# A change to a kernel

A Trainium2 kernel in raw Bass. Each change is traced through the code before it is run; then its result is given, and at the end why.

## The inputs

The reference program's inputs, by name, type and shape:

~~~text
x: float32 [32, 256, 256]
condB_t: float32 [32]
itok_B_34_63: int32 [32]
fside_Bx16xSxS_0: float32 [32, 16, 256, 256]
itok_B_0_7: int32 [32]
condB_dt: float32 [32]
mask_Bx1xSxS_bk0: bool [32, 1, 256, 256]
L0_cond_W1: float32 [128, 512]
L0_cond_b1: float32 [512]
L0_cond_W2: float32 [512, 512]
L0_cond_b2: float32 [512]
L0_cond_Wsc: float32 [512, 256]
L0_cond_bsc: float32 [256]
L0_cond_Wsh: float32 [512, 256]
L0_cond_bsh: float32 [256]
L0_cond_gamma: float32 [256, 256]
L0_cond_beta: float32 [256, 256]
L0_cond_W_in: float32 [256, 256]
L0_cond_b_in: float32 [256]
L0_cond_W_out: float32 [256, 256]
L0_cond_b_out: float32 [256]
L1_cond_W_ada: float32 [256, 512]
L1_cond_b_ada: float32 [512]
L1_cond_Wq: float32 [256, 256]
L1_cond_bq: float32 [256]
L1_cond_Wk: float32 [256, 256]
L1_cond_bk: float32 [256]
L1_cond_Wv: float32 [256, 256]
L1_cond_bv: float32 [256]
L1_cond_Wo: float32 [256, 256]
L1_cond_bo: float32 [256]
L1_cond_W1: float32 [256, 1024]
L1_cond_b1: float32 [1024]
L1_cond_W2: float32 [1024, 256]
L1_cond_b2: float32 [256]
L1_cond_g2: float32 [256]
L1_cond_beta2: float32 [256]
L2_cond_Wi: float32 [8, 256, 1024]
L2_cond_bi: float32 [8, 1024]
L2_cond_Wo: float32 [8, 1024, 256]
L2_cond_bo: float32 [8, 256]
L2_cond_gamma: float32 [8, 256]
L2_cond_beta: float32 [8, 256]
L3_cond_A_grid: float32 [2, 256, 256]
L3_cond_B_grid: float32 [3, 256, 256]
~~~

## The kernel

This version passes the check below. Parts that the changes do not touch are left out, as marked.

~~~python
import math
from contextlib import ExitStack
import concourse.bass as bass
import numpy as np
from concourse import mybir
BATCHES, SEQ, DIM, HEADS, FF, EXPERTS = 32, 256, 256, 16, 1024, 8
NOISE = 128
P = 128
HD = DIM // HEADS
CH = DIM // P
FC = FF // P
HEADS_PER_CHUNK = P // HD
HEADS_PER_GROUP = 4
GROUPS = HEADS // HEADS_PER_GROUP
RING = 3
BIAS_BUFFERS = 2
COEFS = K_MIXED, K_RIGHT, K_LEFT, K_ROW, K_MIDDLE, K_SECOND = range(6)
PARTS = 2
PV_LAG = 2
TWO_PI = 2.0 * math.pi
ROUND = 12582912.0
COND = 4 * CH
def stencil_matrices():
    first = np.zeros((SEQ, SEQ), np.float32)
    second = np.zeros((SEQ, SEQ), np.float32)
    for i in range(1, SEQ - 1):
        first[i, i - 1], first[i, i + 1] = -0.5, 0.5
        second[i, i - 1], second[i, i], second[i, i + 1] = 1.0, -2.0, 1.0
    first[0, :3] = (-1.5, 2.0, -0.5)
    first[-1, -3:] = (0.5, -2.0, 1.5)
    second[0, :4] = (2.0, -5.0, 4.0, -1.0)
    second[-1, -4:] = (-1.0, 4.0, -5.0, 2.0)
    return first, second
def build_program(nc, d, out):
    f32, f32r, i32, u8 = mybir.dt.float32, mybir.dt.float32r, mybir.dt.int32, mybir.dt.uint8
    ALU, ACT, AX = mybir.AluOpType, mybir.ActivationFunctionType, mybir.AxisListType
    PE_, DVE_ = nc.tensor, nc.vector
    ctx = ExitStack()
    with ctx:
        def sb(name, shape, dt=f32):
            return ctx.enter_context(nc.sbuf_tensor(name, [P] + shape, dt))
        def bank(name):
            return ctx.enter_context(nc.psum_tensor(name, [P, CH, DIM], f32))
        def sem(name):
            return ctx.enter_context(nc.semaphore(name))
        w_in, w_out = sb("w_in", [CH, DIM]), sb("w_out", [CH, DIM])
# ... lines 47 to 49 left out
        w_ff1, w_ff2 = sb("w_ff1", [CH, FF]), sb("w_ff2", [FC, DIM])
# ... lines 51 to 57 left out
        cols = sb("cols", [44])
# ... lines 59 to 61 left out
        cond_all, cond = sb("cond_all", [BATCHES, COND]), sb("cond", [COND])
        dt_all, dt = sb("dt_all", [BATCHES]), sb("dt", [1])
        expert = ctx.enter_context(nc.sbuf_tensor("expert", [1, BATCHES], i32))
        B_OUT, B_V, B_O, B_FF2 = range(4)
        C_BIN, C_BK, C_G2, C_BETA2, C_BQ, C_FF1 = 0, 2, 4, 6, 8, 10
        C_B1, C_B2, C_BSC, C_BSH, C_ADA = 18, 22, 26, 28, 30
        C_FREQ0, C_FREQ1, C_EVEN, C_ODD, C_PHASE = 34, 35, 36, 37, 38
        NEG_HALF = 0
        xT, mask_u8 = sb("xT", [CH, SEQ]), sb("mask_u8", [CH, SEQ], u8)
        bias = sb("bias", [BIAS_BUFFERS, HEADS_PER_GROUP, CH, SEQ])
        stat6, stat2, stat4 = sb("stat6", [CH, 6]), sb("stat2", [CH, 2]), sb("stat4", [4])
        varA, rstdA = sb("varA", [CH]), sb("rstdA", [CH])
        half_w, gate = sb("half_w", [CH, SEQ]), sb("gate", [CH, SEQ])
        h1 = sb("h1", [CH, SEQ])
# ... lines 76 to 78 left out
        x1T, x1T_kept_sb = sb("x1T", [CH, SEQ]), half_w
# ... lines 80 to 84 left out
        statB6, statB2 = sb("statB6", [CH, 6]), sb("statB2", [CH, 2])
        varB, rstdB = sb("varB", [CH]), sb("rstdB", [CH])
        x2_bias, xn2, hT = sb("x2_bias", [CH, DIM]), sb("xn2", [CH, DIM]), sb("hT", [CH, SEQ])
        hidden = sb("hidden", [FC, SEQ])
        x2, x3, x3_bias, x3T = gate, xn2, x2_bias, hT
        y = sb("y", [CH, DIM])
        f, field = y, x3
        q_parts, k_parts = sb("q_parts", [PARTS, CH, SEQ], f32r), sb("k_parts", [PARTS, CH, SEQ], f32r)
        prod = sb("prod", [3, CH, DIM])
        diff = sb("diff", [2, CH, DIM])
        edge = sb("edge", [2, CH, 2, 4])
        res = sb("res", [CH, DIM])
        S = [bank("S0"), bank("S1")]
        T = [bank("T0"), bank("T1")]
        C = bank("C")
        G = [bank("G0"), bank("G1")]
        F = bank("F")
# ... lines 102 to 111 left out
        t_i = ctx.enter_context(nc.sbuf_tensor("t_i", [P, BATCHES], i32))
# ... lines 113 to 125 left out
        with nc.Block() as block:
            @block.sync
            def _(sp):
                sp.dma_start(cols[:, :], d["cols"]).then_inc(cond_loaded, 16)
                sp.dma_start(t_f[:, 0, :], d["condB_t"].rearrange("(a n) -> a n", a=1).to_broadcast([P, BATCHES])).then_inc(cond_loaded, 16)
                sp.dma_start(t_i[:, :], d["itok_B_34_63"].rearrange("(a n) -> a n", a=1).to_broadcast([P, BATCHES])).then_inc(cond_loaded, 16)
                sp.dma_start(dt_all[:, :], d["condB_dt"].rearrange("(a n) -> a n", a=1).to_broadcast([P, BATCHES])).then_inc(cond_loaded, 16)
                sp.dma_start(s_w1, d["L0_cond_W1"]).then_inc(cond_loaded, 16)
                sp.dma_start(s_select, d["select"]).then_inc(select_loaded, 16)
                for dst, name in stage_loads:
                    sp.dma_start(dst, d[name].rearrange("(c p) n -> p c n", p=P)).then_inc(cond_loaded, 16)
                for a in range(2):
                    sp.dma_start(grids[:, a, :, :], d["L3_cond_A_grid"][a, :, :].rearrange("(c p) n -> p c n", p=P)).then_inc(cond_loaded, 16)
                for a in range(3):
                    sp.dma_start(grids[:, 2 + a, :, :], d["L3_cond_B_grid"][a, :, :].rearrange("(c p) n -> p c n", p=P)).then_inc(cond_loaded, 16)
                sp.dma_start(w_q[:, :, :], d["L1_cond_Wq"].rearrange("(c p) n -> p c n", p=P)).then_inc(w_q_loaded, 16)
                for dst, name in weight_loads:
                    sp.dma_start(dst[:, :, :], d[name].rearrange("(c p) n -> p c n", p=P)).then_inc(weights_loaded, 16)
                for a, name in enumerate(("L0_cond_b_out", "L1_cond_bv", "L1_cond_bo", "L1_cond_b2")):
                    sp.dma_start(rows[:, a, :], d[name].rearrange("(a n) -> a n", a=1).to_broadcast([P, DIM])).then_inc(weights_loaded, 16)
                sp.dma_start(expert[:, :], d["itok_B_0_7"].rearrange("(a n) -> a n", a=1)).then_inc(expert_loaded, 16)
                sp.wait_ge(expert_loaded, 16)
                sp.wait_ge(weights_loaded, 16 * (len(weight_loads) + 4))
            @block.gpsimd
            def _(pool):
                pool.memset(ident[:, :], 0.0).then_inc(ident_zeroed, 1)
                pool.memset(mean_w[:, :], 1.0 / P).then_inc(tables_made, 1)
                pool.memset(consts[:, 0:4], -0.5).then_inc(ex1_free, 1)
                pool.memset(consts[:, 4:8], -0.5).then_inc(ex2_free, 1)
                pool.memset(consts[:, 8:16], -0.5).then_inc(ex_small_free, 1)
                pool.memset(edge_coef[:, :, :, :, :], 0.0).then_inc(edges_cleared, 1)
                pool.memset(v_band[:, :, :].bitcast(f32), 0.0).then_inc(band_cleared, 1)
                pool.wait_ge(ident_zeroed, 1)
                pool.affine_select(out=ident[:, :], in_=ident[:, :], compare_op=ALU.not_equal, fill=1.0,
                                   base=0, pattern=[[-1, P]], channel_multiplier=1).then_inc(tables_made, 1)
            @block.vector
            def _(dve):
# ... lines 163 to 221 left out
                N = DIM
# ... lines 223 to 235 left out
            def _(act):
                act.wait_ge(angles_ready, 1)
                act.activation(emb[:, 0:3, :], ang[:, 12:15, :], ACT.Sin).then_inc(sines_ready, 1)
                act.wait_ge(select_loaded, 16)
                act.activation(select[:, :, :, :].rearrange("p a i n -> p (a i n)"), s_select, ACT.Copy)
                act.wait_ge(silu_half, 1)
                act.activation(emb[:, 5:7, :], emb[:, 3:5, :], ACT.Tanh).then_inc(silu_tanh, 1)
                act.wait_ge(silu_half, 2)
                act.activation(hid[:, 4:8, :], hid[:, 0:4, :], ACT.Tanh).then_inc(silu_tanh, 1)
            @block.tensor
            def _(pe):
                pe.wait_ge(cond_loaded, 16 * 14)
                pe.wait_ge(emb_ready, 1)
                for c in range(4):
                    last = pe.matmul(G[0][:, 0, c * BATCHES:(c + 1) * BATCHES], s_w1[:, c * P:(c + 1) * P], emb[:, 0, :], start=True, stop=True)
                last.then_inc(mlp_mm, 1)
                for c in range(4):
                    for k in range(2):
                        pe.matmul(F[:, 1, c * BATCHES:(c + 1) * BATCHES], s_ada[:, k, c * P:(c + 1) * P], emb[:, 1 + k, :], start=k == 0, stop=k == 1)
                pe.wait_ge(mlp_act, 1)
                for c in range(4):
                    for k in range(4):
                        last = pe.matmul(G[1][:, 0, c * BATCHES:(c + 1) * BATCHES], s_w2[:, k, c * P:(c + 1) * P], hid[:, 8 + k, :], start=k == 0, stop=k == 3)
                last.then_inc(mlp_mm, 1)
                pe.wait_ge(mlp_act, 2)
                for w, base in ((s_wsc, 0), (s_wsh, 2)):
                    for c in range(2):
                        for k in range(4):
                            last = pe.matmul(F[:, 0, (base + c) * BATCHES:(base + c + 1) * BATCHES], w[:, k, c * P:(c + 1) * P], hid[:, 12 + k, :], start=k == 0, stop=k == 3)
                last.then_inc(mlp_mm, 1)
        xT_loaded, x_loaded, mask_loaded = sem("xT_loaded"), sem("x_loaded"), sem("mask_loaded")
# ... lines 267 to 269 left out
        bias_free = [sem(f"bias_free{g}") for g in range(GROUPS)]
        stored = sem("stored")
        momentsA1_ready, momentsA2_ready, act1_ready, act2_ready, xn_ready, xn2_ready, x3_ready = (sem(n) for n in (
            "momentsA1_ready", "momentsA2_ready", "act1_ready", "act2_ready", "xn_ready", "xn2_ready", "x3_ready"))
        q_parts_ready, k_parts_ready, v_read, v_band_ready, k_stacked, probsT_ready, attnT_ready, expert_read = (sem(n) for n in (
            "q_parts_ready", "k_parts_ready", "v_read", "v_band_ready", "k_stacked", "probsT_ready", "attnT_ready", "expert_read"))
        probs_ready = sem("probs_ready")
        hT_ready, ff1_ready, x1T_ready, x3T_ready, q_stacked, ex_hidden_ready = (sem(n) for n in (
            "hT_ready", "ff1_ready", "x1T_ready", "x3T_ready", "q_stacked", "ex_hidden_ready"))
        stats1_done, stats2_done, proj_done, mm2_done, ff2_done, v_done = (sem(n) for n in (
            "stats1_done", "stats2_done", "proj_done", "mm2_done", "ff2_done", "v_done"))
        scores_done, k_select_done, attnT_done, ex2_done, stencil_done = (sem(n) for n in (
            "scores_done", "k_select_done", "attnT_done", "ex2_done", "stencil_done"))
        probsT_done, mm1_done, hT_done, ff1_done, x1T_done, x3T_done, qk_done, q_select_done, ex1_done = (sem(n) for n in (
            "probsT_done", "mm1_done", "hT_done", "ff1_done", "x1T_done", "x3T_done", "qk_done", "q_select_done", "ex1_done"))
# ... lines 285 to 288 left out
        varA_ready, rstdA_ready, varB_ready, rstdB_ready, varY_ready, rstdY_ready, x_bias_ready, x2_bias_ready = (sem(n) for n in (
            "varA_ready", "rstdA_ready", "varB_ready", "rstdB_ready", "varY_ready", "rstdY_ready", "x_bias_ready", "x2_bias_ready"))
        bias_masked, x3_for_bias, x3_bias_ready, y_ready, f_ready, edges_ready, terms_ready = (sem(n) for n in (
            "bias_masked", "x3_for_bias", "x3_bias_ready", "y_ready", "f_ready", "edges_ready", "terms_ready"))
        inner_ready, x1T_kept = sem("inner_ready"), sem("x1T_kept")
        AHEAD = 2
        LATER = HEADS - AHEAD
        def settle(eng, counts):
            for s, n in counts:
                eng.sem_inc(s, -n)
        def sync_body(sp, front, attention, tail):
            used = []
            def reuse(s):
                sp.wait_ge(s, 1)
                used.append(s)
            def chunked(src, b):
                return d[src][bass.ds(b, 1), :, :].rearrange("a (c p) n -> p (a c) n", p=P)
            def load_bias(b, g, free):
                if free is not None:
                    reuse(bias_free[free])
                src = d["fside"][bass.ds(b, 1), g, :, :].rearrange("a p (h c n) -> p (a h) c n", h=HEADS_PER_GROUP, c=CH)
                sp.dma_start(bias[:, g % BIAS_BUFFERS, :, :, :], src).then_inc(bias_loaded[g], 16)
            later = not (isinstance(front, int) and front == 0)
            if front is not None:
                if later:
                    reuse(xT_free)
                sp.dma_start(xT[:, :, :], chunked("xT", front)).then_inc(xT_loaded, 16)
                if later:
                    reuse(x_free)
# ... lines 318 to 344 left out
        def transposes(pe, dst, src):
            for c in range(CH):
                for r in range(CH):
                    last = pe.transpose(dst[:, c, r * P:(r + 1) * P], src[:, r, c * P:(c + 1) * P], ident[:, :])
            return last
        def feature_major(pe, dst, w, srcT):
            for c in range(CH):
                for k in range(CH):
                    last = pe.matmul(dst[:, c, :], w[:, k, c * P:(c + 1) * P], srcT[:, k, :], start=k == 0, stop=k == CH - 1)
            return last
        def row_major(pe, dst, srcT, w, r, chunks):
            for k in range(chunks):
                last = pe.matmul(dst[:, r, :], srcT[:, k, r * P:(r + 1) * P], w[:, k, :], start=k == 0, stop=k == chunks - 1)
            return last
        def tensor_body(pe, front, attention, tail):
            def hidden_layer(w, srcT, done, read, groups):
                for j in groups:
                    if j >= 2:
                        pe.wait_ge(read, j - 1)
                    for u in range(CH):
                        c = CH * j + u
                        for k in range(CH):
                            last = pe.matmul(G[(j + 1) % 2][:, u, :], w[:, k, c * P:(c + 1) * P], srcT[:, k, :], start=k == 0, stop=k == CH - 1)
                    last.then_inc(done, 1)
            def scores(h):
                part = P // 2 * (h % 2)
                for r in range(CH):
                    last = pe.matmul(S[h % 2][:, r, :], q_stack[part:part + P // 2, h // 2, r * P:(r + 1) * P],
                                     k_stack[part:part + P // 2, h // 2, :], start=True, stop=True)
                last.then_inc(scores_done, 1)
            def values(h):
                g, j = h // HEADS_PER_GROUP, h % HEADS_PER_GROUP
                pe.wait_ge(probsT_ready, h + 1)
                if j == 0 and g > 0:
                    pe.wait_ge(attnT_ready, g)
                at = P * h + 32 * (HEADS_PER_GROUP - 1 - j)
                for k in range(CH):
                    for part in (1, 0):
                        first, final = k == 0 and part == 1, k == CH - 1 and part == 0
                        last = pe.matmul(C[:, g % 2, :], v_band[:, k, at:at + P], probsT[:, part, h % RING, k, :],
                                         start=first and j == 0, stop=final and j == HEADS_PER_GROUP - 1)
                if j == HEADS_PER_GROUP - 1:
                    last.then_inc(attnT_done, 1)
            def stack(dst, parts, patterns, i):
                for c in range(CH):
                    for a in range(PARTS):
                        last = pe.matmul(dst[:, c, :], select[:, patterns[a], i, :], parts[:, a, c, :], start=a == 0, stop=a == 1)
                return last
            for h in range(HEADS):
                if h == HEADS - 2 and front:
                    settle(pe, [(s, 1) for s in (momentsA1_ready, act1_ready, momentsA2_ready, act2_ready, xn_ready, x1T_ready, q_parts_ready)])
                if h == HEADS - 2 and tail:
                    settle(pe, [(s, 1) for s in (xn2_ready, hT_ready, x3_ready, x3T_ready)] + ([(expert_read, 1)] if front else [])
                           + [(ff1_ready, 4), (ex1_loaded, 16), (ex2_loaded, 16), (ex_hidden_ready, 4)])
                if attention:
                    pe.wait_ge(probs_ready, h + 1)
                    transposes(pe, T[h % 2], probs[:, h % RING, :, :]).then_inc(probsT_done, 1)
                    if h + AHEAD < HEADS:
                        scores(h + AHEAD)
                    if h >= PV_LAG:
                        values(h - PV_LAG)
                if h == 0 and tail:
                    pe.wait_ge(xn2_ready, 1)
                    transposes(pe, G[0], xn2).then_inc(hT_done, 1)
                if h == 1 and front:
                    pe.wait_ge(momentsA1_ready, 1)
                    pe.matmul(F[:, 0, 0:2], mean_w[:, :], stat4[:, 0:2], start=True, stop=True).then_inc(stats1_done, 1)
                if h == 1 and tail:
                    pe.wait_ge(hT_ready, 1)
                    hidden_layer(w_ff1, hT, ff1_done, ff1_ready, (0, 1))
                if h == 2 and tail:
                    hidden_layer(w_ff1, hT, ff1_done, ff1_ready, (2, 3))
                if h == 3 and tail:
                    pe.wait_ge(ff1_ready, 4)
                    row_major(pe, G[1], hidden, w_ff2, 0, FC)
                if h == 4 and front:
                    pe.wait_ge(act1_ready, 1)
                    feature_major(pe, F, w_in, gate).then_inc(mm1_done, 1)
                if h == 5 and front:
                    pe.wait_ge(momentsA2_ready, 1)
                    pe.matmul(F[:, 0, 0:2], mean_w[:, :], stat4[:, 2:4], start=True, stop=True).then_inc(stats2_done, 1)
                if h == 5 and tail:
                    row_major(pe, G[1], hidden, w_ff2, 1, FC).then_inc(ff2_done, 1)
                if h == 6 and front:
                    pe.wait_ge(act2_ready, 1)
                    for r in range(CH):
                        last = row_major(pe, F, gate, w_out, r, CH)
                    last.then_inc(mm2_done, 1)
                if h == 6 and tail:
                    pe.wait_ge(x3_ready, 1)
                    transposes(pe, G[0], x3).then_inc(x3T_done, 1)
                if h == 7 and tail:
                    pe.wait_ge(x3T_ready, 1)
                    pe.wait_ge(ex1_loaded, 16)
                    hidden_layer(w_ex1, x3T, ex1_done, ex_hidden_ready, (0, 1))
                if h == 8 and tail:
                    hidden_layer(w_ex1, x3T, ex1_done, ex_hidden_ready, (2, 3))
                if h == 9 and tail:
                    pe.wait_ge(ex2_loaded, 16)
                    pe.wait_ge(ex_hidden_ready, 4)
                    row_major(pe, G[1], hidden, w_ex2, 0, FC)
                if h == 9 and front:
                    pe.wait_ge(xn_ready, 1)
                    transposes(pe, F, x0).then_inc(x1T_done, 1)
                if h == 10 and front:
                    pe.wait_ge(x1T_ready, 1)
                    feature_major(pe, F, w_q, x1T).then_inc(qk_done, 1)
                if h == 11 and tail:
                    row_major(pe, G[1], hidden, w_ex2, 1, FC).then_inc(ex2_done, 1)
                if h == 12 and front:
                    pe.wait_ge(q_parts_ready, 1)
# ... lines 456 to 458 left out
                if h == 13 and front:
                    if tail:
                        pe.wait_ge(expert_read, 1)
                    feature_major(pe, G[1], w_k, x1T).then_inc(qk_done, 1)
                if h >= HEADS - 2 and front:
                    stack(S[h % 2], q_parts, (0, 1), h % 2).then_inc(q_select_done, 1)
# ... lines 465 to 510 left out
        def v_places(r, part):
            lo = P - 32 + HD * part
            return v_band[:, r, :].rearrange("p (h x) -> p h x", x=P)[:, 0:HEADS, lo:lo + HD]
        def v_heads(src, r):
            return src[:, r, :].rearrange("p (h e) -> p h e", e=HD)
        def scalar_body(act, front, attention, tail):
            def affine(dst, src, scale, shift):
                for c in range(CH):
                    last = act.activation(dst[:, c, :], src[:, c, :], ACT.Identity,
                                          bias=shift[:, c:c + 1], scale=scale[:, c:c + 1] if scale is not None else 1.0)
                return last
            def softmax(h, k):
                for r in range(CH):
                    act.wait_ge(logits_ready, CH * k + r + 1)
                    p = probs[:, h % RING, r, :]
                    last = act.activation(p, p, ACT.Exp, scale=-1.0, bias=neg_max[:, h % 2, r, h:h + 1], accum_out=denom[:, r, h:h + 1])
                last.then_inc(exp_done, 1)
                if h % HEADS_PER_GROUP == HEADS_PER_GROUP - 1:
                    act.drain().then_inc(bias_free[h // HEADS_PER_GROUP], 1)
            def query_stack(i):
                act.wait_ge(q_select_done, i + 1)
                act.activation(q_stack[:, i::4, :], S[i % 2][:, :, :], ACT.Copy).then_inc(q_stacked, 1)
            def qk_high(parts, src, bias_cols, k):
                act.wait_ge(qk_done, k)
                affine(parts[:, 0, :, :], src, None, bias_cols).then_inc(qk_high_ready, 1)
            for h in range(HEADS):
                if h == HEADS - 2 and front:
                    settle(act, [(half_ready, 2), (mm1_done, 1), (x1T_done, 1), (qk_done, 2)] + ([(x1T_kept, 1)] if attention else []))
                if h == HEADS - 2 and tail is not None:
                    settle(act, [(hT_done, 1), (ff1_done, 4), (x3T_done, 1), (ex_cols_loaded, 16), (ex1_done, 4)])
                if attention:
                    act.wait_ge(probsT_done, h + 1)
                    act.activation(probsT[:, 0, h % RING, :, :], T[h % 2][:, :, :], ACT.Copy).then_inc(probsT_high_ready, 1)
                    if h + AHEAD < HEADS:
                        softmax(h + AHEAD, h)
                if h == 0 and tail is not None:
                    act.wait_ge(hT_done, 1)
                    affine(hT, G[0], cols[:, C_G2:C_G2 + CH], cols[:, C_BETA2:C_BETA2 + CH]).then_inc(hT_ready, 1)
                if h == 1 and tail is not None:
                    for j in range(4):
                        act.wait_ge(ff1_done, j + 1)
                        for u in range(CH):
                            c = CH * j + u
                            last = act.activation(hidden[:, c, :], G[(j + 1) % 2][:, u, :], ACT.Gelu_apprx_sigmoid, bias=cols[:, C_FF1 + c:C_FF1 + c + 1])
                        last.then_inc(ff1_ready, 1)
                if h == 2 and front:
                    act.wait_ge(half_ready, 1)
                    act.activation(gate[:, :, :], half_w[:, :, :], ACT.Tanh).then_inc(tanh_ready, 1)
                if h == 4 and front:
                    act.wait_ge(mm1_done, 1)
                    affine(h1, F, None, cols[:, C_BIN:C_BIN + CH]).then_inc(h1_ready, 1)
                if h == 5 and front:
                    act.wait_ge(half_ready, 2)
                    act.activation(gate[:, :, :], half_w[:, :, :], ACT.Tanh).then_inc(tanh_ready, 1)
                if h == 6 and tail is not None:
                    act.wait_ge(x3T_done, 1)
                    act.activation(x3T[:, :, :], G[0][:, :, :], ACT.Copy).then_inc(x3T_ready, 1)
                if h == 7 and tail is not None:
                    act.wait_ge(ex_cols_loaded, 16)
# ... lines 570 to 577 left out
                if h == 9 and front:
                    act.wait_ge(x1T_done, 1)
                    if attention:
                        act.wait_ge(x1T_kept, 1)
                    affine(x1T, F, cond[:, 4:4 + CH], cond[:, 6:6 + CH]).then_inc(x1T_ready, 1)
                    act.drain().then_inc(x_free, 1)
                if h == 10 and front:
# ... lines 585 to 598 left out
            if tail is not None:
                act.wait_ge(res_ready, 1)
                act.dma_start(out[bass.ds(tail, 1), :, :].rearrange("a (c p) n -> p (a c) n", p=P), res[:, :, :]).then_inc(stored, 16)
            heads = (LATER if attention else 0) + (AHEAD if front else 0)
            counts = [(logits_ready, CH * heads)] if front or attention else []
# ... lines 604 to 613 left out
        def vector_body(dve, front, attention, tail, first_store):
            def layer_moments(src, s6, s2, var, eps):
                for r in range(CH):
                    dve.bn_stats(out=s6[:, r, :], in_=src[:, r, :])
                dve.drain()
                for r in range(CH):
                    dve.bn_aggr(out=s2[:, r, :], in_=s6[:, r, :])
                dve.drain()
                return dve.tensor_scalar(var[:, :], s2[:, :, 1], eps, None, ALU.add)
            def normalise(dst, src, s2, rstd):
                for r in range(CH):
                    last = dve.tensor_scalar(dst[:, r, :], src[:, r, :], s2[:, r, 0:1], rstd[:, r:r + 1], ALU.subtract, ALU.mult)
                return last
            def partition_moments(src, k):
                dve.bn_stats(out=stat6[:, 0, :], in_=src[:, :, :].rearrange("p c n -> p (c n)"))
                dve.drain()
                dve.bn_aggr(out=stat2[:, 0, :], in_=stat6[:, 0, :])
                dve.drain()
                dve.tensor_copy(stat4[:, 2 * k:2 * k + 1], stat2[:, 0, 0:1])
                dve.scalar_tensor_tensor(out=stat4[:, 2 * k + 1:2 * k + 2], in0=stat2[:, 0, 0:1], scalar=stat2[:, 0, 0:1], in1=stat2[:, 0, 1:2],
                                         op0=ALU.mult, op1=ALU.add)
                return dve.drain()
            def global_variance():
                dve.tensor_copy(stat2[:, 1, :], F[:, 0, 0:2])
                dve.drain()
                dve.scalar_tensor_tensor(out=varA[:, 1:2], in0=stat2[:, 1, 0:1], scalar=stat2[:, 1, 0:1], in1=stat2[:, 1, 1:2],
                                         op0=ALU.mult, op1=ALU.subtract)
                dve.drain()
                return dve.tensor_scalar(varA[:, 0:1], varA[:, 1:2], -1.0, 1e-5, ALU.mult, ALU.add)
            def silu_argument(src, free):
                ins = dve.scalar_tensor_tensor(out=h1[:, :, :], in0=src[:, :, :], scalar=stat2[:, 1, 0:1], in1=gammaT[:, :, :],
                                               op0=ALU.subtract, op1=ALU.mult)
                if free is not None:
                    ins.then_inc(free, 1)
                dve.drain()
                dve.scalar_tensor_tensor(out=h1[:, :, :], in0=h1[:, :, :], scalar=rstdA[:, 0:1], in1=betaT[:, :, :], op0=ALU.mult, op1=ALU.add)
                dve.drain()
                for c in range(CH):
                    last = dve.tensor_scalar(half_w[:, c, :], h1[:, c, :], cond[:, c:c + 1], cond[:, 2 + c:3 + c], ALU.mult, ALU.add)
                return last
            def silu_product():
                return dve.scalar_tensor_tensor(out=gate[:, :, :], in0=gate[:, :, :], scalar=1.0, in1=half_w[:, :, :], op0=ALU.add, op1=ALU.mult)
            def logits(h, k):
                dve.wait_ge(scores_done, k + 1)
                dve.wait_ge(bias_masked, k + 1)
                for r in range(CH):
                    dve.tensor_tensor_reduce(out=probs[:, h % RING, r, :], in0=S[h % 2][:, r, :],
                                             in1=bias[:, h // HEADS_PER_GROUP % BIAS_BUFFERS, h % HEADS_PER_GROUP, r, :], scale=1.0, scalar=3.0e38,
                                             op0=ALU.add, op1=ALU.min, accum_out=neg_max[:, h % 2, r, h:h + 1]).then_inc(logits_ready, 1)
            def softmax_division(h, k):
                dve.wait_ge(exp_done, k + 1)
                dve.reciprocal(inv[:, :, h:h + 1], denom[:, :, h:h + 1])
                dve.drain()
                for r in range(CH):
                    p = probs[:, h % RING, r, :]
                    last = dve.tensor_scalar(p, p, inv[:, r, h:h + 1], None, ALU.mult)
                last.then_inc(probs_ready, 1)
            def group_output(g):
                dve.wait_ge(attnT_done, g + 1)
                dve.tensor_copy(attnT[:, g, :], C[:, g % 2, :]).then_inc(attnT_ready, 1)
            def qk_low(parts, src, bias_cols, k):
                dve.wait_ge(qk_high_ready, k)
                for c in range(CH):
                    last = dve.scalar_tensor_tensor(out=parts[:, 1, c, :], in0=src[:, c, :], scalar=bias_cols[:, c:c + 1], in1=parts[:, 0, c, :],
                                                    op0=ALU.add, op1=ALU.subtract)
                return last
            for h in range(HEADS):
# ... lines 681 to 689 left out
                    dve.tensor_tensor(out=probsT[:, 1, h % RING, :, :], in0=T[h % 2][:, :, :], in1=probsT[:, 0, h % RING, :, :], op=ALU.subtract)\
                        .then_inc(probsT_ready, 1)
                    if h + AHEAD < HEADS:
                        softmax_division(h + AHEAD, h)
                    if h % HEADS_PER_GROUP == PV_LAG - 1 and h >= HEADS_PER_GROUP:
                        group_output(h // HEADS_PER_GROUP - 1)
                if h == 1 and front is not None:
                    dve.wait_ge(stats1_done, 1)
                    global_variance().then_inc(varA_ready, 1)
                if h == 1 and front is not None:
                    dve.wait_ge(rstdA_ready, 1)
                    silu_argument(xT, xT_free).then_inc(half_ready, 1)
                if h == 2 and front is not None:
                    dve.wait_ge(tanh_ready, 1)
                    silu_product().then_inc(act1_ready, 1)
                if h == 4 and front is not None:
                    dve.wait_ge(h1_ready, 1)
                    partition_moments(h1, 1).then_inc(momentsA2_ready, 1)
                if h == 5 and front is not None:
                    dve.wait_ge(stats2_done, 1)
                    global_variance().then_inc(varA_ready, 1)
                    dve.wait_ge(rstdA_ready, 2)
                    silu_argument(h1, None).then_inc(half_ready, 1)
                    dve.wait_ge(tanh_ready, 2)
                    silu_product().then_inc(act2_ready, 1)
                if h == 5 and tail is not None:
                    dve.wait_ge(ff2_done, 1)
                    dve.wait_ge(x2_bias_ready, 1)
                    dve.tensor_tensor(out=x3[:, :, :], in0=G[1][:, :, :], in1=x2_bias[:, :, :], op=ALU.add).then_inc(x3_ready, 1)
                    dve.drain().then_inc(x3_for_bias, 1)
                if h == 6 and front is not None:
                    dve.wait_ge(mm2_done, 1)
                    dve.wait_ge(x_bias_ready, 1)
                    dve.tensor_tensor(out=x0[:, :, :], in0=F[:, :, :], in1=x_bias[:, :, :], op=ALU.add)
                    dve.drain()
                    layer_moments(x0, stat6, stat2, varA, 1e-5).then_inc(varA_ready, 1)
                if h == 7 and front is not None:
                    dve.wait_ge(rstdA_ready, 3)
                    normalise(x0, x0, stat2, rstdA).then_inc(xn_ready, 1)
                if h == 10 and front is not None:
                    qk_low(q_parts, F, q_cols, 1).then_inc(q_parts_ready, 1)
                if h == 11 and tail is not None:
                    dve.wait_ge(ex2_done, 1)
# ... lines 733 to 735 left out
                    if front is not None:
                        d_.then_inc(expert_read, 1)
                    layer_moments(y, statB6, statB2, varB, 1e-12).then_inc(varY_ready, 1)
                if h == 12 and tail is not None:
                    dve.wait_ge(rstdY_ready, 1)
                    normalise(y, y, statB2, rstdB).then_inc(y_ready, 1)
                if h == 12 and front is not None:
                    dve.wait_ge(v_done, 1)
                    dve.tensor_tensor(out=v[:, :, :], in0=F[:, :, :], in1=rows[:, B_V:B_V + 1, :].to_broadcast([P, CH, DIM]), op=ALU.add)\
                        .then_inc(v_read, 1)
                if h == 13 and front is not None:
                    qk_low(k_parts, G[1], cols[:, C_BK:C_BK + CH], 2).then_inc(k_parts_ready, 1)
                if h == 13 and tail is not None:
                    dve.wait_ge(f_ready, 1)
# ... lines 750 to 773 left out
            if attention:
                dve.wait_ge(proj_done, 1)
                dve.tensor_tensor(out=x2[:, :, :], in0=G[1][:, :, :], in1=rows[:, B_O:B_O + 1, :].to_broadcast([P, CH, DIM]), op=ALU.add)
                dve.drain()
                layer_moments(x2, statB6, statB2, varB, 1e-5).then_inc(varB_ready, 1)
                if front is not None:
                    dve.wait_ge(v_high_ready, 1)
                    for r in range(CH):
                        last = dve.tensor_tensor(out=v_places(r, 1), in0=v_heads(v, r), in1=v_places(r, 0), op=ALU.subtract)
                    last.then_inc(v_band_ready, 1)
            if tail is not None:
                dve.tensor_copy(dt[:, :], dt_all[:, bass.ds(tail, 1)])
                dve.drain()
                dve.wait_ge(terms_ready, 1)
                dve.scalar_tensor_tensor(out=field[:, :, :], in0=diff[:, 1, :, :], scalar=dt[:, 0:1], in1=f[:, :, :], op0=ALU.mult, op1=ALU.add)
                dve.drain()
                dve.wait_ge(stencil_done, 1)
                if not first_store:
                    dve.wait_ge(stored, 16)
                dve.scalar_tensor_tensor(out=res[:, :, :], in0=G[0][:, :, :], scalar=dt[:, 0:1], in1=field[:, :, :], op0=ALU.mult, op1=ALU.add)
                dve.drain()
                dve.tensor_scalar(res[:, :, :], res[:, :, :], 0.0, None, ALU.max).then_inc(res_ready, 1)
            if attention:
                dve.wait_ge(rstdB_ready, 1)
                normalise(xn2, x2, statB2, rstdB).then_inc(xn2_ready, 1)
            counts = [(s, (LATER if attention else 0) + (AHEAD if front is not None else 0)) for s in (scores_done, bias_masked, exp_done)] \
                if attention or front is not None else []
            if front is not None:
                counts += [(k_select_done, 4), (v_high_ready, 1)]
            if attention:
                counts += [(probsT_high_ready, HEADS), (attnT_done, GROUPS), (proj_done, 1), (rstdB_ready, 1)]
            if tail is not None:
                counts += [(terms_ready, 1), (stencil_done, 1)]
                if not first_store:
                    counts += [(stored, 16)]
            settle(dve, counts)
        def vector_iteration(dve, front, attention, tail, first_store):
            if front is not None:
                dve.tensor_copy(cond[:, :], cond_all[:, bass.ds(front, 1), :].rearrange("p a n -> p (a n)"))
                dve.wait_ge(xT_loaded, 16)
                dve.bn_stats(out=stat6[:, 0, :], in_=xT[:, :, :].rearrange("p c n -> p (c n)"))
                dve.drain()
                dve.bn_aggr(out=stat2[:, 0, :], in_=stat6[:, 0, :])
                dve.drain()
                dve.tensor_copy(stat4[:, 0:1], stat2[:, 0, 0:1])
                dve.scalar_tensor_tensor(out=stat4[:, 1:2], in0=stat2[:, 0, 0:1], scalar=stat2[:, 0, 0:1], in1=stat2[:, 0, 1:2],
                                         op0=ALU.mult, op1=ALU.add)
                dve.drain().then_inc(momentsA1_ready, 1)
            vector_body(dve, front, attention, tail, first_store)
        def pool_body(pool, front, attention, tail):
            def rsqrt(var, rstd, n):
                return pool.tensor_tensor(out=rstd[:, 0:n], in0=var[:, 0:n], in1=consts[:, NEG_HALF:NEG_HALF + n], op=ALU.pow)
            def mask_bias(heads):
                for h in heads:
                    if h % HEADS_PER_GROUP == 0:
                        pool.wait_ge(bias_loaded[h // HEADS_PER_GROUP], 16)
                    t = bias[:, h // HEADS_PER_GROUP % BIAS_BUFFERS, h % HEADS_PER_GROUP, :, :]
                    pool.tensor_tensor(out=t, in0=mask_far[:, :, :], in1=t, op=ALU.subtract).then_inc(bias_masked, 1)
            def product(slot, k):
                return pool.tensor_tensor(out=prod[:, slot, :, :], in0=coef[:, k, :, :], in1=f[:, :, :], op=ALU.mult)
            def add_row(dst, src, row):
                return pool.tensor_tensor(out=dst[:, :, :], in0=src[:, :, :], in1=row.to_broadcast([P, CH, DIM]), op=ALU.add)
            for h in range(HEADS):
# ... lines 837 to 839 left out
                if h == 1 and front:
                    pool.wait_ge(varA_ready, 1)
                    rsqrt(varA, rstdA, 1).then_inc(rstdA_ready, 1)
                if h == 3 and front:
                    pool.wait_ge(x_loaded, 16)
                    add_row(x_bias, x, rows[:, B_OUT:B_OUT + 1, :]).then_inc(x_bias_ready, 1)
                if h == 5 and front:
                    pool.wait_ge(varA_ready, 2)
                    rsqrt(varA, rstdA, 1).then_inc(rstdA_ready, 1)
                if h == 5 and tail:
                    pool.wait_ge(x3_for_bias, 1)
                    pool.wait_ge(ex_rows_loaded, 16)
                    add_row(x3_bias, x3, ex_rows[:, 0:1, :]).then_inc(x3_bias_ready, 1)
                if h == 6 and front:
                    pool.wait_ge(varA_ready, 3)
                    rsqrt(varA, rstdA, CH).then_inc(rstdA_ready, 1)
                if h == 7 and attention:
                    pool.tensor_copy(x1T_kept_sb[:, :, :], x1T[:, :, :]).then_inc(x1T_kept, 1)
                if h == 11 and front:
                    pool.wait_ge(mask_loaded, 16)
                    pool.drain()
                    pool.tensor_scalar(mask_far[:, :, :], mask_u8[:, :, :], 1.0e38, 1.0, ALU.mult, ALU.mult).then_inc(mask_free, 1)
                    pool.drain()
                if h == 11 and tail:
                    pool.wait_ge(varY_ready, 1)
                    rsqrt(varB, rstdB, CH).then_inc(rstdY_ready, 1)
                if h == 12 and tail:
                    pool.wait_ge(y_ready, 1)
# ... lines 868 to 892 left out
            if attention:
                pool.wait_ge(varB_ready, 1)
                rsqrt(varB, rstdB, CH).then_inc(rstdB_ready, 1)
                add_row(x2_bias, x2, rows[:, B_FF2:B_FF2 + 1, :]).then_inc(x2_bias_ready, 1)
            if front:
                mask_bias(range(2, HEADS_PER_GROUP))
# ... lines 899 to 905 left out
            settle(pool, counts)
        def program(eng, body, **first):
            body(eng, 0, None, None)
            body(eng, 1, 0, None)
            body(eng, 2, 1, 0, **first)
            with eng.Fori(2, BATCHES - 1) as i:
                body(eng, i + 1, i, i - 1)
            body(eng, None, BATCHES - 1, BATCHES - 2)
            body(eng, None, None, BATCHES - 1)
        def flags(body):
            return lambda eng, front, attention, tail: body(eng, front is not None, attention is not None, tail is not None)
        with nc.Block() as block:
            @block.sync
            def _(sp):
                program(sp, sync_body)
            @block.tensor
            def _(pe):
                program(pe, flags(tensor_body))
            @block.scalar
            def _(act):
                program(act, lambda eng, f_, a_, t_: scalar_body(eng, f_ is not None, a_ is not None, t_))
            @block.vector
            def _(dve):
                program(dve, lambda eng, f_, a_, t_, first_store=False: vector_iteration(eng, f_, a_ is not None, t_, first_store),
                        first_store=True)
                dve.wait_ge(stored, 16)
            @block.gpsimd
            def _(pool):
                program(pool, flags(pool_body))
def columns(v):
    return np.asarray(v).reshape(-1, P).T
def kernel(**inputs):
# ... lines 938 to 958 left out
    cols = np.concatenate([columns(g[n]) for n in (
        "L0_cond_b_in", "L1_cond_bk", "L1_cond_g2", "L1_cond_beta2", "L1_cond_bq", "L1_cond_b1", "L0_cond_b1", "L0_cond_b2",
        "L0_cond_bsc", "L0_cond_bsh", "L1_cond_b_ada")] + [tables], axis=1)
# ... lines 962 to 978 left out
    for n, a in arrays.items():
        a = np.ascontiguousarray(a)
        sent[f"in_{n}"] = a
        d[n] = nc.dram_tensor(f"in_{n}", a.shape, _mybir.dt.from_np(a.dtype), kind="ExternalInput").ap()
    out = nc.dram_tensor("out", (BATCHES, SEQ, DIM), _mybir.dt.float32, kind="ExternalOutput").ap()
# ... lines 984 to 987 left out
~~~

## The check

Each version is built for the chip and then run in the instruction-level simulator with its race detector on. The run must end, and the outputs must be finite and agree with the reference within bounds. A version can fail by a data race, a semaphore race, a deadlock, NaN or inf, wrong values, a read of memory that it has not written, or a refusal by the build. The simulator fills memory that was never written with NaN and refuses most reads of bytes that still belong to an earlier tile.

## Change 1, to the kernel above

~~~diff
--- before.py
+++ after.py
@@ -88,7 +88,7 @@
         hidden = sb("hidden", [FC, SEQ])
         x2, x3, x3_bias, x3T = gate, xn2, x2_bias, hT
         y = sb("y", [CH, DIM])
-        f, field = y, x3
+        f, field = y, h1
         q_parts, k_parts = sb("q_parts", [PARTS, CH, SEQ], f32r), sb("k_parts", [PARTS, CH, SEQ], f32r)
         prod = sb("prod", [3, CH, DIM])
         diff = sb("diff", [2, CH, DIM])
@@ -273,7 +273,7 @@
             "momentsA1_ready", "momentsA2_ready", "act1_ready", "act2_ready", "xn_ready", "xn2_ready", "x3_ready"))
         q_parts_ready, k_parts_ready, v_read, v_band_ready, k_stacked, probsT_ready, attnT_ready, expert_read = (sem(n) for n in (
             "q_parts_ready", "k_parts_ready", "v_read", "v_band_ready", "k_stacked", "probsT_ready", "attnT_ready", "expert_read"))
-        probs_ready = sem("probs_ready")
+        probs_ready, field_read = sem("probs_ready"), sem("field_read")
         hT_ready, ff1_ready, x1T_ready, x3T_ready, q_stacked, ex_hidden_ready = (sem(n) for n in (
             "hT_ready", "ff1_ready", "x1T_ready", "x3T_ready", "q_stacked", "ex_hidden_ready"))
         stats1_done, stats2_done, proj_done, mm2_done, ff2_done, v_done = (sem(n) for n in (
@@ -394,7 +394,7 @@
                 if h == HEADS - 2 and front:
                     settle(pe, [(s, 1) for s in (momentsA1_ready, act1_ready, momentsA2_ready, act2_ready, xn_ready, x1T_ready, q_parts_ready)])
                 if h == HEADS - 2 and tail:
-                    settle(pe, [(s, 1) for s in (xn2_ready, hT_ready, x3_ready, x3T_ready)] + ([(expert_read, 1)] if front else [])
+                    settle(pe, ([] if front else [(field_read, 1)]) + [(s, 1) for s in (xn2_ready, hT_ready, x3_ready, x3T_ready)] + ([(expert_read, 1)] if front else [])
                            + [(ff1_ready, 4), (ex1_loaded, 16), (ex2_loaded, 16), (ex_hidden_ready, 4)])
                 if attention:
                     pe.wait_ge(probs_ready, h + 1)
@@ -405,11 +405,13 @@
                         values(h - PV_LAG)
                 if h == 0 and tail:
                     pe.wait_ge(xn2_ready, 1)
-                    transposes(pe, G[0], xn2).then_inc(hT_done, 1)
+                    transposes(pe, G[1], xn2).then_inc(hT_done, 1)
                 if h == 1 and front:
                     pe.wait_ge(momentsA1_ready, 1)
                     pe.matmul(F[:, 0, 0:2], mean_w[:, :], stat4[:, 0:2], start=True, stop=True).then_inc(stats1_done, 1)
                 if h == 1 and tail:
+                    if not front:
+                        pe.wait_ge(field_read, 1)
                     pe.wait_ge(hT_ready, 1)
                     hidden_layer(w_ff1, hT, ff1_done, ff1_ready, (0, 1))
                 if h == 2 and tail:
@@ -420,16 +422,11 @@
                 if h == 4 and front:
                     pe.wait_ge(act1_ready, 1)
                     feature_major(pe, F, w_in, gate).then_inc(mm1_done, 1)
+                if h == 5 and tail:
+                    row_major(pe, G[1], hidden, w_ff2, 1, FC).then_inc(ff2_done, 1)
                 if h == 5 and front:
                     pe.wait_ge(momentsA2_ready, 1)
                     pe.matmul(F[:, 0, 0:2], mean_w[:, :], stat4[:, 2:4], start=True, stop=True).then_inc(stats2_done, 1)
-                if h == 5 and tail:
-                    row_major(pe, G[1], hidden, w_ff2, 1, FC).then_inc(ff2_done, 1)
-                if h == 6 and front:
-                    pe.wait_ge(act2_ready, 1)
-                    for r in range(CH):
-                        last = row_major(pe, F, gate, w_out, r, CH)
-                    last.then_inc(mm2_done, 1)
                 if h == 6 and tail:
                     pe.wait_ge(x3_ready, 1)
                     transposes(pe, G[0], x3).then_inc(x3T_done, 1)
@@ -437,6 +434,11 @@
                     pe.wait_ge(x3T_ready, 1)
                     pe.wait_ge(ex1_loaded, 16)
                     hidden_layer(w_ex1, x3T, ex1_done, ex_hidden_ready, (0, 1))
+                if h == 7 and front:
+                    pe.wait_ge(act2_ready, 1)
+                    for r in range(CH):
+                        last = row_major(pe, F, gate, w_out, r, CH)
+                    last.then_inc(mm2_done, 1)
                 if h == 8 and tail:
                     hidden_layer(w_ex1, x3T, ex1_done, ex_hidden_ready, (2, 3))
                 if h == 9 and tail:
@@ -541,11 +543,11 @@
                 if attention:
                     act.wait_ge(probsT_done, h + 1)
                     act.activation(probsT[:, 0, h % RING, :, :], T[h % 2][:, :, :], ACT.Copy).then_inc(probsT_high_ready, 1)
-                    if h + AHEAD < HEADS:
-                        softmax(h + AHEAD, h)
                 if h == 0 and tail is not None:
                     act.wait_ge(hT_done, 1)
-                    affine(hT, G[0], cols[:, C_G2:C_G2 + CH], cols[:, C_BETA2:C_BETA2 + CH]).then_inc(hT_ready, 1)
+                    affine(hT, G[1], cols[:, C_G2:C_G2 + CH], cols[:, C_BETA2:C_BETA2 + CH]).then_inc(hT_ready, 1)
+                if attention and h + AHEAD < HEADS:
+                    softmax(h + AHEAD, h)
                 if h == 1 and tail is not None:
                     for j in range(4):
                         act.wait_ge(ff1_done, j + 1)
@@ -693,6 +695,19 @@
                         softmax_division(h + AHEAD, h)
                     if h % HEADS_PER_GROUP == PV_LAG - 1 and h >= HEADS_PER_GROUP:
                         group_output(h // HEADS_PER_GROUP - 1)
+                if h == 1 and front is None:
+                    dve.drain().then_inc(field_read, 1)
+                if h == 1 and front is not None:
+                    dve.tensor_copy(cond[:, :], cond_all[:, bass.ds(front, 1), :].rearrange("p a n -> p (a n)"))
+                    dve.wait_ge(xT_loaded, 16)
+                    dve.bn_stats(out=stat6[:, 0, :], in_=xT[:, :, :].rearrange("p c n -> p (c n)"))
+                    dve.drain()
+                    dve.bn_aggr(out=stat2[:, 0, :], in_=stat6[:, 0, :])
+                    dve.drain()
+                    dve.tensor_copy(stat4[:, 0:1], stat2[:, 0, 0:1])
+                    dve.scalar_tensor_tensor(out=stat4[:, 1:2], in0=stat2[:, 0, 0:1], scalar=stat2[:, 0, 0:1], in1=stat2[:, 0, 1:2],
+                                             op0=ALU.mult, op1=ALU.add)
+                    dve.drain().then_inc(momentsA1_ready, 1)
                 if h == 1 and front is not None:
                     dve.wait_ge(stats1_done, 1)
                     global_variance().then_inc(varA_ready, 1)
@@ -705,6 +720,11 @@
                 if h == 4 and front is not None:
                     dve.wait_ge(h1_ready, 1)
                     partition_moments(h1, 1).then_inc(momentsA2_ready, 1)
+                if h == 5 and tail is not None:
+                    dve.wait_ge(ff2_done, 1)
+                    dve.wait_ge(x2_bias_ready, 1)
+                    dve.tensor_tensor(out=x3[:, :, :], in0=G[1][:, :, :], in1=x2_bias[:, :, :], op=ALU.add).then_inc(x3_ready, 1)
+                    dve.drain().then_inc(x3_for_bias, 1)
                 if h == 5 and front is not None:
                     dve.wait_ge(stats2_done, 1)
                     global_variance().then_inc(varA_ready, 1)
@@ -712,18 +732,13 @@
                     silu_argument(h1, None).then_inc(half_ready, 1)
                     dve.wait_ge(tanh_ready, 2)
                     silu_product().then_inc(act2_ready, 1)
-                if h == 5 and tail is not None:
-                    dve.wait_ge(ff2_done, 1)
-                    dve.wait_ge(x2_bias_ready, 1)
-                    dve.tensor_tensor(out=x3[:, :, :], in0=G[1][:, :, :], in1=x2_bias[:, :, :], op=ALU.add).then_inc(x3_ready, 1)
-                    dve.drain().then_inc(x3_for_bias, 1)
-                if h == 6 and front is not None:
+                if h == 7 and front is not None:
                     dve.wait_ge(mm2_done, 1)
                     dve.wait_ge(x_bias_ready, 1)
                     dve.tensor_tensor(out=x0[:, :, :], in0=F[:, :, :], in1=x_bias[:, :, :], op=ALU.add)
                     dve.drain()
                     layer_moments(x0, stat6, stat2, varA, 1e-5).then_inc(varA_ready, 1)
-                if h == 7 and front is not None:
+                if h == 8 and front is not None:
                     dve.wait_ge(rstdA_ready, 3)
                     normalise(x0, x0, stat2, rstdA).then_inc(xn_ready, 1)
                 if h == 10 and front is not None:
@@ -781,6 +796,9 @@
                     for r in range(CH):
                         last = dve.tensor_tensor(out=v_places(r, 1), in0=v_heads(v, r), in1=v_places(r, 0), op=ALU.subtract)
                     last.then_inc(v_band_ready, 1)
+            if attention:
+                dve.wait_ge(rstdB_ready, 1)
+                normalise(xn2, x2, statB2, rstdB).then_inc(xn2_ready, 1)
             if tail is not None:
                 dve.tensor_copy(dt[:, :], dt_all[:, bass.ds(tail, 1)])
                 dve.drain()
@@ -793,9 +811,6 @@
                 dve.scalar_tensor_tensor(out=res[:, :, :], in0=G[0][:, :, :], scalar=dt[:, 0:1], in1=field[:, :, :], op0=ALU.mult, op1=ALU.add)
                 dve.drain()
                 dve.tensor_scalar(res[:, :, :], res[:, :, :], 0.0, None, ALU.max).then_inc(res_ready, 1)
-            if attention:
-                dve.wait_ge(rstdB_ready, 1)
-                normalise(xn2, x2, statB2, rstdB).then_inc(xn2_ready, 1)
             counts = [(s, (LATER if attention else 0) + (AHEAD if front is not None else 0)) for s in (scores_done, bias_masked, exp_done)] \
                 if attention or front is not None else []
             if front is not None:
@@ -807,19 +822,6 @@
                 if not first_store:
                     counts += [(stored, 16)]
             settle(dve, counts)
-        def vector_iteration(dve, front, attention, tail, first_store):
-            if front is not None:
-                dve.tensor_copy(cond[:, :], cond_all[:, bass.ds(front, 1), :].rearrange("p a n -> p (a n)"))
-                dve.wait_ge(xT_loaded, 16)
-                dve.bn_stats(out=stat6[:, 0, :], in_=xT[:, :, :].rearrange("p c n -> p (c n)"))
-                dve.drain()
-                dve.bn_aggr(out=stat2[:, 0, :], in_=stat6[:, 0, :])
-                dve.drain()
-                dve.tensor_copy(stat4[:, 0:1], stat2[:, 0, 0:1])
-                dve.scalar_tensor_tensor(out=stat4[:, 1:2], in0=stat2[:, 0, 0:1], scalar=stat2[:, 0, 0:1], in1=stat2[:, 0, 1:2],
-                                         op0=ALU.mult, op1=ALU.add)
-                dve.drain().then_inc(momentsA1_ready, 1)
-            vector_body(dve, front, attention, tail, first_store)
         def pool_body(pool, front, attention, tail):
             def rsqrt(var, rstd, n):
                 return pool.tensor_tensor(out=rstd[:, 0:n], in0=var[:, 0:n], in1=consts[:, NEG_HALF:NEG_HALF + n], op=ALU.pow)
@@ -843,14 +845,14 @@
                 if h == 3 and front:
                     pool.wait_ge(x_loaded, 16)
                     add_row(x_bias, x, rows[:, B_OUT:B_OUT + 1, :]).then_inc(x_bias_ready, 1)
-                if h == 5 and front:
-                    pool.wait_ge(varA_ready, 2)
-                    rsqrt(varA, rstdA, 1).then_inc(rstdA_ready, 1)
                 if h == 5 and tail:
                     pool.wait_ge(x3_for_bias, 1)
                     pool.wait_ge(ex_rows_loaded, 16)
                     add_row(x3_bias, x3, ex_rows[:, 0:1, :]).then_inc(x3_bias_ready, 1)
-                if h == 6 and front:
+                if h == 5 and front:
+                    pool.wait_ge(varA_ready, 2)
+                    rsqrt(varA, rstdA, 1).then_inc(rstdA_ready, 1)
+                if h == 7 and front:
                     pool.wait_ge(varA_ready, 3)
                     rsqrt(varA, rstdA, CH).then_inc(rstdA_ready, 1)
                 if h == 7 and attention:
@@ -926,7 +928,7 @@
                 program(act, lambda eng, f_, a_, t_: scalar_body(eng, f_ is not None, a_ is not None, t_))
             @block.vector
             def _(dve):
-                program(dve, lambda eng, f_, a_, t_, first_store=False: vector_iteration(eng, f_, a_ is not None, t_, first_store),
+                program(dve, lambda eng, f_, a_, t_, first_store=False: vector_body(eng, f_, a_ is not None, t_, first_store),
                         first_store=True)
                 dve.wait_ge(stored, 16)
             @block.gpsimd
~~~

### Trace

1. Hunks in order.
 - `field` moves from `x3` (the `xn2` buffer) to `h1`.
 - New semaphore `field_read`. PE settles it when there is a tail and no front.
 - PE h=0 transposes `xn2` into G[1] instead of G[0].
 - PE h=1 waits `field_read` without a front.
 - PE h=5 puts ff2 before stats2, and mm2 moves from h=6 to h=7, after the first expert layers.
 - ACT h=0 reads hT from G[1], before `softmax(2)`.
 - DVE h=1 takes over the `cond` copy, the `xT` moments and `momentsA1_ready`, or increments `field_read`.
 - DVE x3 goes first in h=5, the x0 moments move to h=7 and `normalise(x0)` to h=8.
 - DVE `normalise(xn2)` moves ahead of the field and res block.
 - `vector_iteration` is removed.
 - Pool swaps its two h=5 blocks, and the third rsqrt moves to h=7.

2. Does anyone use `h1` while it holds `field`? Printed uses are DVE `silu_argument` at h=1 and h=5, ACT `affine(h1, F, ...)` at h=4, and DVE `partition_moments(h1, 1)`. `field` is written and read only in the DVE tail block after the loop. ACT's h=4 write of the same iteration is behind it, since DVE waited `h1_ready`. ACT's next write needs `mm1_done`, which needs `act1_ready`, which DVE raises at the next h=2. The res read is followed by `dve.drain()`. Whether an unseen line makes another name an alias of `h1` cannot be told. On the printed names the move is clean.

3. May `xn2` be written before `field` is computed? `xn2` shares bytes with x3. Readers of x3 are the PE transposes at h=6 and Pool `add_row(x3_bias, x3, ...)` at h=5. The former raises `x3T_done`, and the whole expert chain to `ex2_done`, which DVE awaits at h=11, lies behind it. Pool's read precedes, on Pool's queue, the rsqrt that raises `rstdB_ready`, and each Q7 core takes its instructions in order, so that completion implies the earlier share is done. `normalise` waits `rstdB_ready`. The old third reader, `field`, is gone from this buffer.

4. Can the early `xn2_ready` let PE overwrite something live? PE at the next h=0 writes G[1]. G[1] last held the projection, read by DVE in `x2 = G[1] + rows`, followed by a drain, before `normalise`. Earlier G[1] readers (`qk_low(k_parts, G[1], ...)`, ACT's high part behind `qk_high_ready`, y) also precede it on DVE. Part of PE's tail code is left out, so a later unseen G[1] use is not guessed at. The stencil result is in G[0], as the res line shows, which explains the bank change.

5. G[0] is the sensitive bank: res may still be reading it while PE runs the next h=0. PE's first G[0] write is `hidden_layer(..., (0, 1))`: j=0 goes to G[(0+1)%2]=G[1], j=1 to G[0].
 - With a front, PE at h=1 first runs `pe.wait_ge(momentsA1_ready, 1)`. DVE now raises that at its own h=1, on a drain, after the previous res.
 - Without a front, it waits `field_read`, again on a DVE drain at h=1.
 - So both branches order the read before the write. j=0 into G[1] waits `hT_ready`, after ACT's read.

 The old position of the moments, before the body, was also after res in program order, so nothing was lost there.

6. Counts of `field_read`. Bodies without a front are (None, 31, 30) and (None, None, 31). DVE increments once in each, and PE, having tail in both, waits 1 and subtracts 1 at h=14. Does the second increment meet the first subtraction? DVE's second h=1 comes after `proj_done` of the first body, which PE raises after its h=14 settle. The value goes 1, 0, 1, 0. `momentsA1_ready` is likewise raised later than before, while PE's settle at h=14 is unchanged.

7. `hT_done` now rises earlier: could PE's increment precede ACT's settle of −1 at h=14? PE's h=0 needs `xn2_ready`, behind `proj_done`, behind values(15), behind `probsT_ready`, behind ACT's h=15 copy, which follows that settle. Ordered.

8. Deadlock at h=0 and 1.
 - ACT h=0 waits `hT_done` before `softmax(2)`. PE h=0 needs `probs_ready` 1 and `xn2_ready`; neither needs `softmax(2)`.
 - DVE's end block waits `rstdB_ready`, then `terms_ready`. Pool needs only `varB_ready`, already raised, for the first.
 - PE h=1 waits `momentsA1_ready`. DVE reaches it after `softmax_division(3)`, which needs ACT's `softmax(3)`, which needs `probsT_done` 2, raised at the top of PE h=1, as are scores(3).
 - ACT h=1 then waits `ff1_done` 4. PE h=2 needs `probs_ready` 3, from DVE h=0.

 No cycle.

9. h=5. PE does ff2 first; `ff2_done` needs only hidden. DVE does x3, raises `x3_for_bias`, then waits stats2. Pool matches: `x3_for_bias` first, then `varA_ready` 2. Here the three agree. PE's stats2 wait on `momentsA2_ready` is met at DVE h=4.

10. h=7. PE waits x3T and ex1, issues the first layers, then waits `act2_ready` and writes F. F's stats2 columns were read before `act2_ready`. DVE h=7 waits `mm2_done`, raises `varA_ready` 3; Pool h=7 waits 3, then copies into `x1T_kept_sb`, which is `half_w`. Does that overwrite `half_w` too soon? The wait is above the copy in the same h, and `silu_product` at DVE h=5 is long past. DVE h=8 waits `rstdA_ready` 3. Pool blocked at h=7 must have masked head 9 for DVE's logits; the mask schedule is among left-out lines, but the old wait at h=6 blocked Pool one step earlier against DVE's same-numbered step.

11. h=8 and 9. PE h=9 waits `xn_ready`, from DVE h=8, which needs `softmax(10)` on ACT h=8. ACT h=7 waits for the expert layers, supplied by PE h=8, whose `probs_ready` 9 comes from DVE h=6. PE h=9's `probs_ready` 10 comes from DVE h=7. It closes.

12. The moved moments: `cond` is written, then drains follow before `silu_argument` reads it. ACT's previous `cond` read at h=9 lies behind `x1T_ready` and `qk_done`. `stat6`, `stat2` and `stat4` have DVE drains between write and read. The wait on `xT_loaded` moved with its block; its settle is in left-out lines. `vector_body` takes the five arguments the lambda passes, and no other printed call of `vector_iteration` remains.

13. Weighing: no printed line gives a fault. The riskiest new access is PE's j=1 write to G[0] against DVE's res read, closed by the h=1 waits on `momentsA1_ready` or `field_read`. Residual risk lies in hidden aliases of `h1`, hidden G[1] uses and hidden settles. The forecast is a pass.

Verdict before the run: it passes the check (chance of passing: 83 in 100).

### Result

The version passed the check.

## Why change 1 passed

A near version failed with a data race:

~~~text
RaceCondition: Single-core race (core 0)
WRITE(half_w) without proper synchronization with prior op WRITE(half_w) which is Pool instruction #34, but this WRITE is only synchronized with Pool instructions through #32.
Prior Instruction I-4273 :  PL TensorCopy out=[dt.float32@half_w_set:[[512, 128], [1, 512]]] in=[dt.float32@x1T_set:[[512, 128], [1, 512]]]  update:S[x1T_kept]++1
[cut]
~~~

From that version to this one:

~~~diff
--- before.py
+++ after.py
@@ -853,9 +853,9 @@
                     pool.wait_ge(varA_ready, 2)
                     rsqrt(varA, rstdA, 1).then_inc(rstdA_ready, 1)
-                if h == 6 and attention:
-                    pool.tensor_copy(x1T_kept_sb[:, :, :], x1T[:, :, :]).then_inc(x1T_kept, 1)
                 if h == 7 and front:
                     pool.wait_ge(varA_ready, 3)
                     rsqrt(varA, rstdA, CH).then_inc(rstdA_ready, 1)
+                if h == 7 and attention:
+                    pool.tensor_copy(x1T_kept_sb[:, :, :], x1T[:, :, :]).then_inc(x1T_kept, 1)
                 if h == 11 and front:
                     pool.wait_ge(mask_loaded, 16)
~~~

The place that the near version breaks is `half_w`, which `x1T_kept_sb` aliases. At h=5 DVE's second `silu_argument` writes it after `rstdA_ready` 2, ACT's Tanh reads it, and `silu_product` reads it again. Pool's `tensor_copy(x1T_kept_sb...)` must come after all three, yet has no wait of its own.

It is held by `pool.wait_ge(varA_ready, 3)` in the h=7 block just above it. DVE raises that third count at h=7, after its h=5 `silu_product`, which itself waited `tanh_ready` 2. In the kernel before the change the same wait stood at h=6, ahead of the h=7 copy.

The near version has the copy at h=6 while the wait is at h=7. After the h=5 rsqrt, no printed Pool wait then holds the copy back until `half_w` is free. The message shows that: a WRITE(half_w) is synchronised with Pool only through #32, while the copy is #34. The printed part of the message does not name the later writer; it is likely DVE's h=5 `silu_argument`, and #32 likely the rsqrt behind `rstdA_ready` 2. A write in the next iteration would be covered through the later rsqrt that DVE awaits at h=8.

The rule comes from the code and the message: a shared buffer needs, before another engine overwrites it, a wait that covers its last user.

The trace in hindsight. The forecast was right. Step 10 decided it: it asked whether the copy overwrites `half_w` too soon and closed that with the `varA_ready` 3 wait above the copy, the very order the near version lacks. 

Recounted: `probs_ready` 9 comes from DVE h=6 (head 8) and 10 from h=7; j=1 goes to G[0]; `field_read` runs 1, 0, 1, 0 over the two bodies without a front.

Steps 4, 6, 7, 8, 10, 11 and 12 lean partly on left-out lines: PE's tail, the raise of `proj_done`, Pool's last steps before its `varB_ready` wait, the mask schedule, ACT's expert layers and the settle of `xT_loaded`. The pass settles in the simulator the doubts about hidden aliases of `h1`, hidden G[1] uses and hidden settles; the chip is not run.

To carry over. When a wait is moved to a later step of an unrolled schedule, check every instruction on that engine that relied on it without a wait of its own, above all one writing a buffer under a second name.
